# Self-attention schedule rework: paced maxima and projection steps, value products grouped by tile, the pair sum stored in the odd tile, and a shorter prologue run under the QKV phase

A Trainium2 kernel in raw Bass, reviewed for correctness before it was run.

## The reference

~~~python
import numpy as np
import jax
import jax.numpy as jnp
def _softmax(x, axis=-1):
    return jax.nn.softmax(x, axis=axis)
def _gelu(x):
    return jax.nn.gelu(x, approximate=True)
def _silu(x):
    return jax.nn.silu(x)
def _sigmoid(x):
    return jax.nn.sigmoid(x)
def _layernorm(x, axis=-1, eps=1e-05):
    m = jnp.mean(x, axis=axis, keepdims=True)
    v = jnp.var(x, axis=axis, keepdims=True)
    return (x - m) / jnp.sqrt(v + eps)
def _scatter_add(tgt, idx, src, axis=0):
    return tgt.at[idx].add(src)
def _segment_sum(src, seg, n):
    return jax.ops.segment_sum(src, seg, n)
kernel_name = 'mk_pixart_seq_d2_seqx_r2_33bc91'
def setup_inputs(seed: int=0):
    np.random.seed(seed)
    _w = jnp.asarray
    def _rec_inputs():
        import jax
        import jax.numpy as jnp
        _rk = jax.random.key(seed)
        x = -0.0003929 + 0.9999 * jax.random.normal(jax.random.fold_in(_rk, 1), (8, 512, 512), jnp.float32)
        _lenS = 512 - jax.random.randint(jax.random.fold_in(_rk, 7), (8,), 0, max(1, 512 // 4) + 1, jnp.int32)
        _lenS2 = 77 - jax.random.randint(jax.random.fold_in(_rk, 8), (8,), 0, max(1, 77 // 4) + 1, jnp.int32)
        _ctx_1024P = jax.random.normal(jax.random.fold_in(_rk, 11), (8, 16, 512), jnp.float32)
        _ctx_1024c = jax.random.dirichlet(jax.random.fold_in(_rk, 511), 0.3 * jnp.ones((16,), jnp.float32), (8, 77))
        _ctx_1024t = jnp.einsum('bsk,bkd->bsd', _ctx_1024c, _ctx_1024P)
        _ctx_1024t = _ctx_1024t * jax.lax.rsqrt(jnp.mean(jnp.square(_ctx_1024t)) + 1e-12) * 0.953939
        ctx_1024 = -1.39393e-06 + 0.999914 * (_ctx_1024t + 0.3 * jax.random.normal(jax.random.fold_in(_rk, 611), (8, 77, 512), jnp.float32))
        cond_1024 = -0.00920427 + 1.00102 * jax.random.normal(jax.random.fold_in(_rk, 12), (8, 512), jnp.float32)
        return (x, ctx_1024, cond_1024)
    x, ctx_1024, cond_1024 = _rec_inputs()
    def _L0_xcond_setup():
        import jax, jax.numpy as jnp
        import numpy as np
        EPS = 1e-05
        def _ada_ln(x, c, W_ss, b_ss):
            mu = jnp.mean(x, axis=-1, keepdims=True)
            var = jnp.mean((x - mu) ** 2, axis=-1, keepdims=True)
            h = (x - mu) / jnp.sqrt(var + EPS)
            ss = jax.nn.silu(c) @ W_ss + b_ss
            scale, bias = jnp.split(ss, 2, axis=-1)
            return (1.0 + scale)[:, None, :] * h + bias[:, None, :]
        key = jax.random.key(seed)
        ks = jax.random.split(key, 12)
        B, Lq, Lkv, H = (8, 1024, 256, 512)
        s = 0.02
        return {'x_q': jax.random.normal(ks[0], (B, Lq, H), jnp.float32), 'x_kv': jax.random.normal(ks[1], (B, Lkv, H), jnp.float32), 't_vec': jax.random.normal(ks[2], (B, H), jnp.float32), 'Wq': jax.random.normal(ks[3], (H, H), jnp.float32) * s, 'bq': jnp.zeros((H,), jnp.float32), 'Wkv': jax.random.normal(ks[4], (H, 2 * H), jnp.float32) * s, 'bkv': jnp.zeros((2 * H,), jnp.float32), 'Wp': jax.random.normal(ks[5], (H, H), jnp.float32) * s, 'bp': jnp.zeros((H,), jnp.float32), 'Wss_q': jax.random.normal(ks[6], (H, 2 * H), jnp.float32) * s, 'bss_q': jnp.zeros((2 * H,), jnp.float32), 'Wss_kv': jax.random.normal(ks[7], (H, 2 * H), jnp.float32) * s, 'bss_kv': jnp.zeros((2 * H,), jnp.float32)}
    _L0_xcond_all = _L0_xcond_setup()
    _L0_xcond_in = {k: v for k, v in _L0_xcond_all.items() if k in ('Wq', 'bq', 'Wkv', 'bkv', 'Wp', 'bp', 'Wss_q', 'bss_q', 'Wss_kv', 'bss_kv')}
    del _L0_xcond_all
    def _L1_xcond_setup():
        import jax, jax.numpy as jnp
        import numpy as np
        LN_EPS = 1e-06
        def _ln(x):
            mu = jnp.mean(x, axis=-1, keepdims=True)
            var = jnp.var(x, axis=-1, keepdims=True)
            return (x - mu) * jax.lax.rsqrt(var + LN_EPS)
        key = jax.random.key(seed)
        H, NH = (512, 16)
        B, N, S = (4, 512, 77)
        MLP = int(H * 4.0)
        ks = jax.random.split(key, 20)
        s = 1.0 / np.sqrt(H)
        return {'x': jax.random.normal(ks[0], (B, N, H), jnp.float32), 'c': jax.random.normal(ks[1], (B, H), jnp.float32), 'context': jax.random.normal(ks[2], (B, S, H), jnp.float32), 'W_mod': jax.random.normal(ks[3], (H, 6 * H), jnp.float32) * s, 'b_mod': jnp.zeros((6 * H,), jnp.float32), 'W_qkv': jax.random.normal(ks[4], (H, 3 * H), jnp.float32) * s, 'b_qkv': jnp.zeros((3 * H,), jnp.float32), 'W_proj': jax.random.normal(ks[5], (H, H), jnp.float32) * s, 'b_proj': jnp.zeros((H,), jnp.float32), 'W_qc': jax.random.normal(ks[6], (H, H), jnp.float32) * s, 'b_qc': jnp.zeros((H,), jnp.float32), 'W_kvc': jax.random.normal(ks[7], (H, 2 * H), jnp.float32) * s, 'b_kvc': jnp.zeros((2 * H,), jnp.float32), 'W_cproj': jax.random.normal(ks[8], (H, H), jnp.float32) * s, 'b_cproj': jnp.zeros((H,), jnp.float32), 'W_mlp1': jax.random.normal(ks[9], (H, MLP), jnp.float32) * s, 'b_mlp1': jnp.zeros((MLP,), jnp.float32), 'W_mlp2': jax.random.normal(ks[10], (MLP, H), jnp.float32) * (1.0 / np.sqrt(MLP)), 'b_mlp2': jnp.zeros((H,), jnp.float32)}
    _L1_xcond_all = _L1_xcond_setup()
    _L1_xcond_in = {k: v for k, v in _L1_xcond_all.items() if k in ('W_mod', 'b_mod', 'W_qkv', 'b_qkv', 'W_proj', 'b_proj', 'W_qc', 'b_qc', 'W_kvc', 'b_kvc', 'W_cproj', 'b_cproj', 'W_mlp1', 'b_mlp1', 'W_mlp2', 'b_mlp2')}
    del _L1_xcond_all
    return {'x': x, 'ctx_1024': ctx_1024, 'cond_1024': cond_1024, 'L0_xcond_Wq': _L0_xcond_in['Wq'], 'L0_xcond_bq': _L0_xcond_in['bq'], 'L0_xcond_Wkv': _L0_xcond_in['Wkv'], 'L0_xcond_bkv': _L0_xcond_in['bkv'], 'L0_xcond_Wp': _L0_xcond_in['Wp'], 'L0_xcond_bp': _L0_xcond_in['bp'], 'L0_xcond_Wss_q': _L0_xcond_in['Wss_q'], 'L0_xcond_bss_q': _L0_xcond_in['bss_q'], 'L0_xcond_Wss_kv': _L0_xcond_in['Wss_kv'], 'L0_xcond_bss_kv': _L0_xcond_in['bss_kv'], 'L1_xcond_W_mod': _L1_xcond_in['W_mod'], 'L1_xcond_b_mod': _L1_xcond_in['b_mod'], 'L1_xcond_W_qkv': _L1_xcond_in['W_qkv'], 'L1_xcond_b_qkv': _L1_xcond_in['b_qkv'], 'L1_xcond_W_proj': _L1_xcond_in['W_proj'], 'L1_xcond_b_proj': _L1_xcond_in['b_proj'], 'L1_xcond_W_qc': _L1_xcond_in['W_qc'], 'L1_xcond_b_qc': _L1_xcond_in['b_qc'], 'L1_xcond_W_kvc': _L1_xcond_in['W_kvc'], 'L1_xcond_b_kvc': _L1_xcond_in['b_kvc'], 'L1_xcond_W_cproj': _L1_xcond_in['W_cproj'], 'L1_xcond_b_cproj': _L1_xcond_in['b_cproj'], 'L1_xcond_W_mlp1': _L1_xcond_in['W_mlp1'], 'L1_xcond_b_mlp1': _L1_xcond_in['b_mlp1'], 'L1_xcond_W_mlp2': _L1_xcond_in['W_mlp2'], 'L1_xcond_b_mlp2': _L1_xcond_in['b_mlp2']}
def reference(x, ctx_1024, cond_1024, L0_xcond_Wq, L0_xcond_bq, L0_xcond_Wkv, L0_xcond_bkv, L0_xcond_Wp, L0_xcond_bp, L0_xcond_Wss_q, L0_xcond_bss_q, L0_xcond_Wss_kv, L0_xcond_bss_kv, L1_xcond_W_mod, L1_xcond_b_mod, L1_xcond_W_qkv, L1_xcond_b_qkv, L1_xcond_W_proj, L1_xcond_b_proj, L1_xcond_W_qc, L1_xcond_b_qc, L1_xcond_W_kvc, L1_xcond_b_kvc, L1_xcond_W_cproj, L1_xcond_b_cproj, L1_xcond_W_mlp1, L1_xcond_b_mlp1, L1_xcond_W_mlp2, L1_xcond_b_mlp2):
    import jax
    import jax.numpy as jnp
    def _L0_xcond_ref(x_q, x_kv, t_vec, Wq, bq, Wkv, bkv, Wp, bp, Wss_q, bss_q, Wss_kv, bss_kv):
        import jax, jax.numpy as jnp
        import numpy as np
        EPS = 1e-05
        def _ada_ln(x, c, W_ss, b_ss):
            mu = jnp.mean(x, axis=-1, keepdims=True)
            var = jnp.mean((x - mu) ** 2, axis=-1, keepdims=True)
            h = (x - mu) / jnp.sqrt(var + EPS)
            ss = jax.nn.silu(c) @ W_ss + b_ss
            scale, bias = jnp.split(ss, 2, axis=-1)
            return (1.0 + scale)[:, None, :] * h + bias[:, None, :]
        B, Lq, H = x_q.shape
        Lkv = x_kv.shape[1]
        nh = 16
        dh = H // nh
        xq = _ada_ln(x_q, t_vec, Wss_q, bss_q)
        xkv = _ada_ln(x_kv, t_vec, Wss_kv, bss_kv)
        q = (xq @ Wq + bq).reshape(B, Lq, nh, dh)
        kv = (xkv @ Wkv + bkv).reshape(B, Lkv, 2, nh, dh)
        k = kv[:, :, 0]
        v = kv[:, :, 1]
        scores = jnp.einsum('bqhd,bkhd->bhqk', q, k) / jnp.sqrt(jnp.float32(dh))
        attn = jax.nn.softmax(scores, axis=-1)
        out = jnp.einsum('bhqk,bkhd->bqhd', attn, v).reshape(B, Lq, H)
        return x_q + (out @ Wp + bp)
    def _L1_xcond_ref(x, c, context, W_mod, b_mod, W_qkv, b_qkv, W_proj, b_proj, W_qc, b_qc, W_kvc, b_kvc, W_cproj, b_cproj, W_mlp1, b_mlp1, W_mlp2, b_mlp2):
        import jax, jax.numpy as jnp
        import numpy as np
        LN_EPS = 1e-06
        def _ln(x):
            mu = jnp.mean(x, axis=-1, keepdims=True)
            var = jnp.var(x, axis=-1, keepdims=True)
            return (x - mu) * jax.lax.rsqrt(var + LN_EPS)
        B, N, H = x.shape
        NH = 16
        hd = H // NH
        scale = hd ** (-0.5)
        c_proj = jax.nn.silu(c) @ W_mod + b_mod
        shift_a, scale_a, gate_a, shift_m, scale_m, gate_m = jnp.split(c_proj, 6, axis=-1)
        def modulate(t, shift, sc):
            return t * (1 + sc[:, None]) + shift[:, None]
        x_norm = modulate(_ln(x), shift_a, scale_a)
        qkv = x_norm @ W_qkv + b_qkv
        q, k, v = jnp.split(qkv, 3, axis=-1)
        q = q.reshape(B, N, NH, hd).transpose(0, 2, 1, 3)
        k = k.reshape(B, N, NH, hd).transpose(0, 2, 1, 3)
        v = v.reshape(B, N, NH, hd).transpose(0, 2, 1, 3)
        attn_w = jax.nn.softmax(jnp.einsum('bhqd,bhkd->bhqk', q, k) * scale, axis=-1)
        attn_out = jnp.einsum('bhqk,bhkd->bhqd', attn_w, v)
        attn_out = attn_out.transpose(0, 2, 1, 3).reshape(B, N, H)
        attn_out = attn_out @ W_proj + b_proj
        x = x + gate_a[:, None] * attn_out
        S = context.shape[1]
        q_c = _ln(x) @ W_qc + b_qc
        kv_c = _ln(context) @ W_kvc + b_kvc
        k_c, v_c = jnp.split(kv_c, 2, axis=-1)
        q_c = q_c.reshape(B, N, NH, hd).transpose(0, 2, 1, 3)
        k_c = k_c.reshape(B, S, NH, hd).transpose(0, 2, 1, 3)
        v_c = v_c.reshape(B, S, NH, hd).transpose(0, 2, 1, 3)
        c_attn_w = jax.nn.softmax(jnp.einsum('bhqd,bhsd->bhqs', q_c, k_c) * scale, axis=-1)
        c_attn_out = jnp.einsum('bhqs,bhsd->bhqd', c_attn_w, v_c)
        c_attn_out = c_attn_out.transpose(0, 2, 1, 3).reshape(B, N, H)
        c_attn_out = c_attn_out @ W_cproj + b_cproj
        x = x + c_attn_out
        x_norm2 = modulate(_ln(x), shift_m, scale_m)
        h = jax.nn.gelu(x_norm2 @ W_mlp1 + b_mlp1)
        h = h @ W_mlp2 + b_mlp2
        x = x + gate_m[:, None] * h
        return x
    x = _L0_xcond_ref(x, ctx_1024, cond_1024, L0_xcond_Wq, L0_xcond_bq, L0_xcond_Wkv, L0_xcond_bkv, L0_xcond_Wp, L0_xcond_bp, L0_xcond_Wss_q, L0_xcond_bss_q, L0_xcond_Wss_kv, L0_xcond_bss_kv)
    x = _L1_xcond_ref(x, cond_1024, ctx_1024, L1_xcond_W_mod, L1_xcond_b_mod, L1_xcond_W_qkv, L1_xcond_b_qkv, L1_xcond_W_proj, L1_xcond_b_proj, L1_xcond_W_qc, L1_xcond_b_qc, L1_xcond_W_kvc, L1_xcond_b_kvc, L1_xcond_W_cproj, L1_xcond_b_cproj, L1_xcond_W_mlp1, L1_xcond_b_mlp1, L1_xcond_W_mlp2, L1_xcond_b_mlp2)
    return x
_drawn_inputs = setup_inputs
def setup_inputs(seed=0):
    import zlib
    import numpy as np
    out = dict(_drawn_inputs(seed))
    spreads = {'L0_xcond_bq': (0.0, 2.0),
     'L0_xcond_bkv': (0.0, 0.1),
     'L0_xcond_bp': (0.0, 0.1),
     'L0_xcond_bss_q': (0.0, 0.8),
     'L0_xcond_bss_kv': (0.0, 0.338),
     'L1_xcond_b_mod': (0.0, 0.1),
     'L1_xcond_b_qkv': (0.0, 0.1),
     'L1_xcond_b_proj': (0.0, 0.1),
     'L1_xcond_b_qc': (0.0, 0.51),
     'L1_xcond_b_kvc': (0.0, 0.1),
     'L1_xcond_b_cproj': (0.0, 0.1),
     'L1_xcond_b_mlp1': (0.0, 0.1),
     'L1_xcond_b_mlp2': (0.0, 0.1)}
    factors = {'L0_xcond_Wq': 7.39, 'L0_xcond_Wss_q': 8.0}
    for name, (base, spread) in spreads.items():
        noise = np.random.default_rng([zlib.crc32(name.encode()), seed]).standard_normal(out[name].shape)
        drawn = base * np.exp(spread * noise) if base else spread * noise
        out[name] = jnp.asarray(drawn.astype(out[name].dtype))
    for name, factor in factors.items():
        out[name] = (out[name] * factor).astype(out[name].dtype)
    return out
~~~

## The kernel before

This version passed the check below.

Parts that the change does not touch are left out, as marked.

~~~python
from contextlib import ExitStack
from dataclasses import dataclass
from concourse import mybir
F32 = mybir.dt.float32
F32R = mybir.dt.float32r
ALU = mybir.AluOpType
ACT = mybir.ActivationFunctionType
AX_X = mybir.AxisListType.X
P = 128
B, N, D = 8, 512, 512
S = 77
NH, HD = 16, 32
GH = P // HD
G = NH // GH
KC = D // P
NT = N // P
HID = 4 * D
JC = HID // P
SCALE = float(HD) ** -0.5
ST = 3 * HD
ST_MAX = ST + 2
CT = B * S
HALF = CT // 2
TT = -(-CT // P)
FULL = CT // P
SEQ = [(b, g) for b in range(B) for g in range(G)]
LAST = len(SEQ)
MODS = ["L0q_scale", "L0q_shift", "L0kv_scale", "L0kv_shift", "a_shift", "a_scale", "m_shift", "m_scale"]
SOURCES = [(f"L0{x}_{what}", f"L0_xcond_Wss_{x}", f"L0_bss_{x}", part)
# ... lines 30 to 32 left out
EARLY = 4
GATES = {"a_gate": 0, "m_gate": 1}
BIAS_COLS = [("L0_bq", D), ("L0_bkv", D), ("L1_b_qkv", 2 * D), ("L1_b_qc", D), ("L1_b_kvc", D), ("L1_b_mlp1", HID),
             ("L0_bss_q", 2 * D), ("L0_bss_kv", 2 * D), ("L1_b_mod", 6 * D), ("L1_b_proj", D), ("L1_b_mlp2", D)]
N_BIAS = sum(n for _, n in BIAS_COLS) // P
BIAS_AT = {name: sum(n for _, n in BIAS_COLS[:i]) // P for i, (name, _) in enumerate(BIAS_COLS)}
KB = 1024
WEIGHT_STAGE, NORM_X, SMALL, WIDE, PARTS, OUTS, S_AT = 0, 8 * KB, 16 * KB, 18592, 22688, 39072, 51360
A_AT = S_AT + 117 * KB + 512
ARENA = A_AT + 40 * KB + 192
A_X, A_O, A_WIDE, A_TURNED, A_ROWS, A_REST = A_AT, A_AT + 8 * KB, A_AT + 32 * KB, A_AT + 36 * KB, A_AT + 38 * KB, A_AT + 40 * KB
# ... lines 44 to 64 left out
class Turns:
    def __init__(self, banks, free):
        self.banks, self.free, self.given, self.of, self.before = list(banks), free, 0, {}, {}
    def take(self, key, freed_at):
# ... lines 69 to 72 left out
        return bk, before
def braid(*generators):
    left = [g for g in generators if g is not None]
    while left:
        for g in list(left):
            if next(g, StopIteration) is StopIteration:
                left.remove(g)
        if left:
            yield
def weave(*generators):
    for _ in braid(*generators):
        pass
def after(steps, generator):
    for _ in range(steps):
        yield
    yield from generator
def some(steps, generator):
    for _ in range(steps):
        next(generator, None)
        yield
def slowly(rounds, generator):
    for _ in generator:
        for _ in range(rounds):
            yield
def idle(steps):
    def quiet(*_):
        for _ in range(steps):
            yield
    return quiet
def nothing(*_):
    return None
def raw(ap):
    return ap.bitcast(F32)
class Program:
    def __init__(self, nc, a, out, ctx):
# ... lines 108 to 110 left out
        self.fence = ctx.enter_context(nc.sbuf_tensor("arena", [P, ARENA // 4], F32))
        self.bank = ctx.enter_context(nc.psum_tensor("banks", [P, 8, 512], F32))
# ... lines 113 to 143 left out
    def at(self, name, shape, offset, dt=F32):
        return self.nc.alloc_sbuf_tensor_at(name, shape, dt, offset=self.base + offset)
    def pair(self, name, shape, hi, lo):
        return self.at(f"{name}_hi", shape, hi, F32R), self.at(f"{name}_lo", shape, lo, F32R)
    def dram(self, name, shape):
        return self.nc.dram_tensor(name, shape, F32, kind="Internal").ap()
    def ring(self, *banks):
        return Turns(banks, self.banks_free)
    def count(self, name, n, by=1):
        if name not in self.sems:
            self.sems[name], self.totals[name] = self.ctx.enter_context(self.nc.semaphore(name)), 0
# ... lines 155 to 162 left out
class Weights:
    AHEAD = 3
# ... lines 165 to 168 left out
    def add(self, w, rows, cols, hi, lo, *freed_at):
        self.pieces.append((w, rows, cols, hi, lo, freed_at))
        return len(self.pieces) - 1
    def columns(self, w, m, pair, at, *freed_at):
        hi, lo = (t[:, :, at * P:(at + 1) * P] for t in pair)
        return self.add(w, (0, w.shape[0] // P), (m * P, (m + 1) * P), hi, lo, *freed_at)
    def chunk(self, w, c, pair, *freed_at):
        hi, lo = (t[:, c:c + 1, :] for t in pair)
        return self.add(w, (c, c + 1), (0, w.shape[1]), hi, lo, *freed_at)
# ... lines 178 to 196 left out
    def split_lo(self, e, dve, p):
        _, _, _, hi, lo, _ = self.pieces[p]
        dve.wait_ge(*self.staged(p))
        dve.wait_ge(*self.hi(p))
        e.tensor_tensor(lo, self.view(p), raw(hi), ALU.subtract).then_inc(self.lo.sem, 1)
class Norm:
    STEPS, HEAD = 1 + NT + 1 + NT + KC, 1 + NT + 1 + NT
# ... lines 204 to 228 left out
    def vector(self, e, dve, b):
# ... lines 230 to 247 left out
        for c in range(KC):
            i = b * KC + c
            dve.wait_ge(*self.hi(i))
            wide = k.wides[k.wide_turns.of[self, i]][:] if self.mods else k.bank[:, self.ring(b).of[self, i], :]
            e.tensor_tensor(xl[:, c, :], wide, raw(xh[:, c, :]), ALU.subtract).then_inc(self.lo.sem, 1)
            yield
    def gpsimd(self, e, pool, b):
# ... lines 255 to 304 left out
def product(e, out_ap, pairs, chunk_ready=None, at_once=3):
# ... lines 306 to 312 left out
    return mm
def whole(generator):
    while True:
        try:
# ... lines 317 to 333 left out
class Prepare:
# ... lines 335 to 407 left out
    def all_stored(self, l):
        j = 1 - l
        return [self.k_stored[j](w) for w in (4, 5, 6, 7)], [self.v_stored[j](t) for t in (3, 4)]
    def run(self, s, following):
        def splits(l, first, n):
            for i in range(first, first + n):
# ... lines 414 to 433 left out
    def sync(self, e, sp):
        k = self.k
        def load_modulation(i):
# ... lines 437 to 439 left out
            for c in range(KC):
                e.dma_start(self.mod_weights(i)[:, c, :], k.a[wname][c * P:(c + 1) * P, part * D:(part + 1) * D]).then_inc(
                    self.mod_loaded[i % 2].sem, 16)
        def begin():
# ... lines 444 to 464 left out
        def split(p):
            if p:
                self.w.stage(e, sp, p + Weights.AHEAD)
        def keys(j):
            yield from self.store_keys(e, sp, j) if j else idle(2 * G)()
        def values(j):
            yield from self.store_values(e, sp, j) if j else idle(TT)()
        return PrepareSteps(begin, modulation=modulation, split=split, keys=keys, values=values)
    def store_keys(self, e, q, j):
        k, l = self.k, 1 - j
        for g in range(G):
            for h in range(2):
# ... lines 477 to 479 left out
                e.dma_start(k.k_ctx[l][:, g * P:(g + 1) * P, h * HALF:(h + 1) * HALF].rearrange("s p t -> p s t"),
                            raw(self.kst[(2 * g + h) % 4][:])).then_inc(self.k_stored[j].sem(2 * g + h), 16)
                yield
    def store_values(self, e, q, j):
# ... lines 484 to 489 left out
    def gpsimd(self, e, pool):
# ... lines 491 to 503 left out
        def turn(j):
# ... lines 505 to 511 left out
            for _ in range(1 + TT + KC):
                yield
        def keys(j):
            yield from idle(2 * G)() if j else self.store_keys(e, pool, j)
        def values(j):
            yield from idle(TT)() if j else self.store_values(e, pool, j)
        return PrepareSteps(begin, gates=gates, turn=turn, keys=keys, values=values)
    def vector(self, e, dve):
# ... lines 520 to 584 left out
        def parts(j):
            xh, xl = self.parts
            for c in range(KC):
                dve.wait_ge(*self.t_hi(j * KC + c))
                e.tensor_tensor(xl[:, c, :], self.xT[j][:, c, :], raw(xh[:, c, :]), ALU.subtract).then_inc(self.t_lo.sem, 1)
                yield
        def keys(j):
            bcol = BIAS_AT[("L0_bkv", "L1_b_kvc")[1 - j]]
            for w in range(2 * G):
# ... lines 594 to 599 left out
                e.scalar_tensor_tensor(tile[:, 1, :], k.bank[:, self.results.of["key", i], 0:HALF], k.bias_cols[:, col:col + 1],
                                       raw(tile[:, 0, :]), ALU.add, ALU.subtract).then_inc(self.k_lo.sem, 1)
                yield
        def values(j):
# ... lines 604 to 775 left out
class CrossAttention:
    LEAD, MAX, ROWS = 4, 3, 2
    HEADS_KEPT = 6
# ... lines 779 to 806 left out
    def place(self):
# ... lines 808 to 816 left out
        self.w_p = k.pair(f"{name}_w_p", [P, KC, D], s_at(at["w_p"]), s_at(at["w_p"] + 8))
    def set_freed(self, parts, q, keys, diagonals, v, bias, p, o, wide, rows, x, context, negated=()):
        self.freed_parts, self.freed_q, self.freed_p, self.freed_v, self.freed_bias = parts, q, p, v, bias
        self.freed_keys, self.freed_diagonals = keys, diagonals
# ... lines 821 to 830 left out
    def add_projection_weights(self, *freed):
        self.wp_at = len(self.w.pieces)
        for c in range(KC):
            self.w.chunk(self.wp, c, self.w_p, *freed)
    def run(self, s, following, beside=None):
        turning = {}
        def quarter(n):
# ... lines 838 to 927 left out
    def sync(self, e, sp):
# ... lines 929 to 931 left out
        def load_keys(b):
# ... lines 933 to 941 left out
            for r, s in ((0, 0), (1, 0), (2, 1)):
                e.dma_start(raw(self.keys[b % 2][r * HD:(r + 1) * HD, :, :]), src[s]).then_inc(self.k_loaded.sem(b), 16)
        def load_diagonals(b):
            if b == 0:
# ... lines 946 to 952 left out
            for h in range(GH):
                for s in range(2):
                    e.dma_start(raw(self.diagonals[b % 2][h * HD:(h + 1) * HD, :, s, h * S:(h + 1) * S]), src[h, :, :, s]).then_inc(
                        self.d_loaded.sem(b), 16)
        def load_values(b):
# ... lines 958 to 962 left out
            if b >= 2:
                sp.wait_ge(*self.av((b - 2) * G + G - 1))
            e.dma_start(self.v[b % 2][:], v_src[b]).then_inc(self.v_loaded.sem(b), 16)
        def load_base(b):
# ... lines 967 to 975 left out
        def query(n):
# ... lines 977 to 980 left out
            sp.wait_ge(*self.q_lo(n))
            e.dma_start(q_parts[b, g].rearrange("s f t -> f s t"), raw(k.outs[n % 2][:])).then_inc(self.q_stored.sem(n), 16)
            yield
        def fetch(n):
# ... lines 985 to 994 left out
            yield
        def max_rows(n):
            sp.wait_ge(*self.row_hi(n))
            sp.wait_ge(*self.row_lo(n))
            for w in range(2):
                e.dma_start(raw(self.q[n % 4][ST + w:ST + w + 1].rearrange("a h (t q) -> a (h t) q", q=P)),
                            raw(k.mr[n % 2][:, w, :])).then_inc(self.rows_put.sem(n), 16)
            yield
        def project(b):
# ... lines 1004 to 1011 left out
    def gpsimd(self, e, pool):
# ... lines 1013 to 1019 left out
        def load_diagonals(b):
            if b < 2:
                for done in self.freed_diagonals[b]:
                    pool.wait_ge(*done)
                e.memset(raw(self.diagonals[b][:]), 0.0).then_inc(self.diagonal_zeros.sem, 1)
        return ContextSteps(load_diagonals=load_diagonals, add_base=add_base,
                            turn=lambda b: self.norm.gpsimd(e, pool, b))
    def vector(self, e, dve):
        k = self.k
        def ones(b):
            for done in self.freed_keys[b]:
                dve.wait_ge(*done)
            e.memset(raw(self.keys[b][ST:ST_MAX]), 1.0).then_inc(self.key_ones.sem, 1)
        def query(n):
            b, g = SEQ[n]
# ... lines 1035 to 1039 left out
            e.scalar_tensor_tensor(out[:, 1, :], k.bank[:, self.query_ring(n).of["query", n], :], k.bias_cols[:, col:col + 1],
                                   raw(out[:, 0, :]), ALU.add, ALU.subtract).then_inc(self.q_lo.sem, 1)
            yield
        def maxima(n):
            if n >= 2:
                dve.wait_ge(*self.rows_turned(n - 2))
# ... lines 1046 to 1048 left out
            for t in range(NT):
# ... lines 1050 to 1055 left out
                yield
        def max_rows(n):
            bk = self.max_banks.of["rows", n]
            dve.wait_ge(*self.row_hi(n))
            e.tensor_tensor(k.mr[n % 2][:, 1, :], k.bank[0:GH * NT, bk, 0:P], raw(k.mr[n % 2][:, 0, :]),
                            ALU.subtract).then_inc(self.row_lo.sem, 1)
            yield
        def finish(n):
            b, g = SEQ[n]
            yield
            dve.wait_ge(*self.summed(n))
            e.transpose(k.turned[:], k.bank[:, self.pairs.of["sums", n], :]).then_inc(self.sums_turned.sem, 1)
            yield
# ... lines 1069 to 1082 left out
            dve.wait_ge(*self.heads_hi(n))
            e.tensor_tensor(o[:, 1, :], w[:], raw(o[:, 0, :]), ALU.subtract).then_inc(self.heads_lo.sem, 1)
        def project(b):
            for t in range(NT):
# ... lines 1087 to 1098 left out
    def tensor(self, e, pe):
        k = self.k
        (qh, ql), (ph, pl) = self.w_q, self.w_p
        def query(n):
# ... lines 1103 to 1112 left out
            yield
        def maxima(n):
            b, g = SEQ[n]
            pe.wait_ge(*self.q_lo(n))
            pe.wait_ge(*self.d_loaded(b))
            out, diagonals = k.outs[n % 2], self.diagonals[b % 2]
            for t in range(NT):
# ... lines 1120 to 1125 left out
                yield
        def max_rows(n):
            bk, before = self.max_banks.take(("rows", n), self.row_lo(n))
            if before:
# ... lines 1130 to 1132 left out
            yield
        def attend(n):
            b, g = SEQ[n]
            pe.wait_ge(*self.q_stacked(n))
            pe.wait_ge(*self.rows_put(n))
            pe.wait_ge(*self.k_loaded(b))
            pe.wait_ge(*self.key_ones(min(b, 1)))
            for h in range(GH):
                i = n * GH + h
# ... lines 1142 to 1147 left out
                if h == 0 and n > 0:
                    values(n - 1)
        def values(n):
            b, g = SEQ[n]
            bk, before = self.pairs.take(("heads", n), self.heads_copied(n))
# ... lines 1153 to 1156 left out
            for h in range(GH):
                mm = e.matmul(k.bank[h * HD:(h + 1) * HD, bk, :], self.v[b % 2][:, (g * GH + h) * HD:(g * GH + h + 1) * HD],
                              self.p[:, (n * GH + h) % self.HEADS_KEPT, :], start=True, stop=True)
            mm.then_inc(self.av.sem, 1)
            bk, before = self.pairs.take(("sums", n), self.sums_turned(n))
            if before:
                pe.wait_ge(*before)
            for h in range(GH):
                mm = e.matmul(k.bank[h * HD:(h + 1) * HD, bk, :], k.ones[0:S, :], self.p[:, (n * GH + h) % self.HEADS_KEPT, :],
                              start=True, stop=True)
            mm.then_inc(self.summed.sem, 1)
        def project(b):
            for t in range(NT):
# ... lines 1170 to 1181 left out
    def scalar(self, e, act):
# ... lines 1183 to 1185 left out
        def query(n):
# ... lines 1187 to 1198 left out
            yield
        def max_rows(n):
            act.wait_ge(*self.rows_turned(n))
            if n >= 2:
# ... lines 1203 to 1208 left out
            yield
        def attend(n):
            for h in range(GH):
                i = n * GH + h
                if i >= self.HEADS_KEPT:
                    act.wait_ge(*self.summed((i - self.HEADS_KEPT) // GH))
                else:
                    for done in self.freed_p:
# ... lines 1217 to 1220 left out
                yield
        def finish(n):
            b, g = SEQ[n]
            act.wait_ge(*self.av(n))
            if n >= 2:
                act.wait_ge(*self.heads_lo(n - 2))
# ... lines 1227 to 1249 left out
class Qkv:
    STEPS_AT = {1: 2, 2: 2, 3: 1, 4: 2, 5: 2, 7: 1}
# ... lines 1252 to 1273 left out
    def run(self, s, following):
# ... lines 1275 to 1277 left out
                s.split(self.w_at + m)
                yield
        def loading(b):
            turning = s.turn(b) if b < B else iter(())
            next(turning, None)
            return turning
        yield from braid(s.turn(0), after(Norm.HEAD, splits()))
        turning = loading(1)
        for b in range(B):
            for m in range(2 * G):
                if b == 0:
                    s.split(self.w_at + G + m)
                s.product(b, m)
                for _ in range(self.STEPS_AT.get(m, 0)):
                    next(turning, None)
                if b >= B - 3:
                    weave(some(2 if b == B - 1 else 1, following))
                elif b == B - 4 and m == G:
                    next(following)
                yield
            for t in range(NT):
                s.value(b, t)
                next(turning, None)
                if b >= B - 3:
                    weave(some(2 if b == B - 1 else 1, following))
                yield
            weave(turning)
            turning = loading(b + 2)
            if B - 6 < b < B - 3:
                next(following)
    def sync(self, e, sp):
        k = self.k
        def begin():
            for done in self.freed_bias:
                sp.wait_ge(*done)
            e.dma_start(self.bias_tile[:], k.a["L1_xcond_b_qkv"][2 * D:3 * D].partition_broadcast(P)).then_inc(self.bias_loaded.sem, 16)
        def product(b, m):
            i = b * 2 * G + m
            sp.wait_ge(*self.hi(i))
            sp.wait_ge(*self.lo(i))
            dst = k.q_parts["self"] if m < G else k.k_self
            e.dma_start(dst[b, m % G].rearrange("s f t -> f s t"), raw(k.outs[self.slot(i)][:])).then_inc(self.stored.sem(i), 16)
        def value(b, t):
            i = b * NT + t
# ... lines 1322 to 1326 left out
    def vector(self, e, dve):
        k = self.k
        def product(b, m):
# ... lines 1330 to 1332 left out
            e.scalar_tensor_tensor(o[:, 1, :], k.bank[:, self.proj.of["qk", i], :], k.bias_cols[:, col:col + 1],
                                   raw(o[:, 0, :]), ALU.add, ALU.subtract).then_inc(self.lo.sem, 1)
        def value(b, t):
            i = b * NT + t
# ... lines 1337 to 1387 left out
    split: object = nothing
    fetch: object = nothing
    load_values: object = nothing
    load_base: object = nothing
    add_base: object = nothing
    maxima: object = idle(GH * NT)
    max_rows: object = idle(1)
    attend: object = idle(GH * NT)
    finish: object = idle(6)
    project: object = idle(4 * NT)
    values: object = nothing
    sum_pair: object = nothing
class SelfAttention:
    FETCH, MAX, ROWS = 3, 2, 1
    AHEAD = (1, 5, 4, 8, 6)
    def __init__(self, k, w, x_in, x_out, wp):
        self.k, self.w, self.x_in, self.x_out, self.wp = k, w, x_in, x_out, wp
        n, c = LAST, k.count
        self.key_ones = c("vector_self_key_ones", 4)
        self.q_fetched, self.k_fetched = k.slots("self_query_stack", 4, n, 3), k.slots("self_key_stack", 4, n, 3)
        self.v_loaded = k.slots("self_values", 3, n)
        self.smax, self.negmax = c("tensor_scores_for_max", n * GH * NT), c("vector_negated_maxima", n * GH * NT)
        self.rows_turned = c("tensor_turned_maxima", n)
        self.row_hi, self.row_lo = c("scalar_max_row_hi", n), c("vector_max_row_lo", n)
        self.rows_put = k.slots("self_max_rows", 4, n, 2)
        self.score, self.exp = c("tensor_scores_by_key", n * NT * GH), c("scalar_exponentials", n * NT * GH)
        self.av, self.summed = c("tensor_value_sums", n * NT), c("tensor_exponential_sums", n * 2)
        self.paired = c("pool_exponential_pairs", (n * 2 - 1) * GH)
        self.heads_copied, self.heads_hi = c("scalar_heads_float32", n), c("scalar_heads_hi", n)
        self.sums_turned, self.inverted = c("vector_sums_turned", n), c("vector_reciprocals", n)
        self.spread, self.normalised = c("vector_reciprocals_spread", n), c("vector_normalised_heads", n)
# ... lines 1419 to 1427 left out
        self.p = [k.at(f"self_exponentials{i}", [P, GH, N], s_at(at)) for i, at in enumerate((32, 40, 64, 72))]
        self.w_p = k.pair("self_w_p", [P, KC, D], s_at(96), s_at(104))
        self.v = [k.at(f"self_values{i}", [P, NT, P], at) for i, at in enumerate((s_at(114), s_at(112), OUTS + 8 * KB))]
        self.gated_rows = k.at("self_gated_rows", [P, D], OUTS + 10 * KB)
        self.gate = k.at("self_gate_and_bias", [P, 2, D], WIDE)
    def add_weights(self, *freed):
        self.wp_at = len(self.w.pieces)
        for c in range(KC):
            self.w.chunk(self.wp, c, self.w_p, *freed)
    def set_freed(self, stack, p, v, gated, gate, gates_stored, qk_stored, v_stored, o, wide, rows, negated, x):
        self.freed_stack, self.freed_p, self.freed_v, self.freed_gated = stack, p, v, gated
        self.freed_gate, self.gates_stored, self.qk_stored, self.v_stored = gate, gates_stored, qk_stored, v_stored
        self.freed_o, self.freed_wide, self.freed_rows, self.freed_negated, self.freed_x = o, wide, rows, negated, x
    def project_ring(self, b):
        return self.products if b < B - 1 else self.last_products
    def finish_steps(self, n):
        return 15 if n < LAST - 1 else 6
    def run(self, s, following):
        for n in range(self.FETCH):
            s.fetch(n)
            if n == self.FETCH - 1:
                s.load_values(0)
            yield
        yield from s.maxima(0)
        yield from braid(s.maxima(1), after(4, s.max_rows(0)))
        yield from braid(s.maxima(2), after(4, s.max_rows(1)))
        for n, (b, g) in enumerate(SEQ):
            if n < G:
                s.split(self.wp_at + n)
            if n + 1 < LAST:
                s.load_values(n + 1)
            if n + self.FETCH < LAST:
                s.fetch(n + self.FETCH)
            side = []
            if g == 1 and b > 0:
                s.add_base(b - 1)
                projecting = s.project(b - 1)
            if g > 0 and b > 0:
                tiles = (0, 1, 2, 1)[g]
                part = after(4 if g == 1 else 0, some(tiles * 4, projecting))
                side += [part] * tiles
            if n >= LAST - len(self.AHEAD):
                side.append(some(self.AHEAD[n - LAST], following))
            yield from braid(s.attend(n), s.finish(n - 1) if n else None, s.maxima(n + self.MAX) if 0 < n < LAST - self.MAX else None,
                             after(2, s.max_rows(n + self.ROWS)) if 0 < n < LAST - self.ROWS else None, *side)
            if g == 0 and b > 0:
                s.load_base(b - 1)
        s.values(LAST - 1, NT - 1)
        s.sum_pair(LAST - 1, 1)
        s.load_base(B - 1)
        yield from braid(s.finish(LAST - 1), some(6, following))
        s.add_base(B - 1)
        yield from braid(s.project(B - 1), some(9, following))
    def sync(self, e, sp):
        k = self.k
        def load_values(n):
            b, g = SEQ[n]
            if n >= 3:
                sp.wait_ge(*self.av((n - 3) * NT + NT - 1))
            else:
                for done in self.freed_v[n]:
                    sp.wait_ge(*done)
            for done in self.v_stored(b):
# ... lines 1491 to 1502 left out
        def fetch(n):
# ... lines 1504 to 1514 left out
            for r, s in enumerate((0, 0, 1)):
                e.dma_start(raw(self.keys[n % 4][r * HD:(r + 1) * HD, :, :]), k.k_self[b, g, s].rearrange(
                    "(h p) t -> p h t", p=HD)).then_inc(self.k_fetched.sem(n), 16)
        def max_rows(n):
            sp.wait_ge(*self.row_hi(n))
            sp.wait_ge(*self.row_lo(n))
            for w in range(2):
                e.dma_start(raw(self.q[n % 4][ST + w:ST + w + 1].rearrange("a h (t q) -> a (h t) q", q=P)),
                            raw(k.mr[n % 2][:, w, :])).then_inc(self.rows_put.sem(n), 16)
            yield
        def project(b):
# ... lines 1526 to 1532 left out
    def gpsimd(self, e, pool):
        k = self.k
        def add_base(b):
            pool.wait_ge(*self.x_loaded(b))
            pool.wait_ge(*self.gate_loaded(b))
            for t in range(NT):
                e.tensor_tensor(k.x[:, t, :], k.x[:, t, :], self.gate[:, 1, :], ALU.add).then_inc(self.based.sem, 1)
        def attend(n):
            for kt in range(NT):
                for h in range(GH):
                    yield
                    if h == 1:
                        if kt:
                            values(n, kt - 1)
                        elif n:
                            values(n - 1, NT - 1)
        def values(n, kt):
            if kt % 2 == 0 or (n, kt) == (LAST - 1, NT - 1):
                return
            pool.wait_ge(*self.exp((n * NT + kt) * GH + GH - 1))
            pool.wait_ge(*self.av(n * NT + kt - 1))
            for h in range(GH):
                e.tensor_tensor(self.p[kt - 1][:, h, :], self.p[kt - 1][:, h, :], self.p[kt][:, h, :],
                                ALU.add).then_inc(self.paired.sem, 1)
        def project(b):
            for t in range(NT):
                i = b * NT + t
                for _ in range(3):
                    yield
                pool.wait_ge(*self.gated(i))
                pool.wait_ge(*self.based(i))
                e.tensor_tensor(k.x[:, t, :], self.gated_rows[:], k.x[:, t, :], ALU.add).then_inc(self.added.sem, 1)
                yield
        return SelfSteps(add_base=add_base, attend=attend, project=project, values=values)
    def vector(self, e, dve):
        k = self.k
        def fetch(n):
            if n >= 4:
                return
            for done in self.freed_stack[n]:
                dve.wait_ge(*done)
            e.memset(raw(self.keys[n][ST:ST_MAX]), 1.0).then_inc(self.key_ones.sem, 1)
        def maxima(n):
            if n >= 2:
                dve.wait_ge(*self.rows_turned(n - 2))
            else:
                for done in self.freed_negated:
                    dve.wait_ge(*done)
            for t in range(NT):
                for h in range(GH):
                    i = (n * NT + t) * GH + h
                    dve.wait_ge(*self.smax(i))
                    e.tensor_reduce(k.nm[n % 2][:, h * NT + t:h * NT + t + 1], k.bank[:, self.max_banks.of["max", i], :],
                                    AX_X, ALU.max, negate=True).then_inc(self.negmax.sem, 1)
                    yield
        def max_rows(n):
            dve.wait_ge(*self.row_hi(n))
            e.tensor_tensor(k.mr[n % 2][:, 1, :], k.bank[0:GH * NT, self.max_banks.of["rows", n], 0:P],
                            raw(k.mr[n % 2][:, 0, :]), ALU.subtract).then_inc(self.row_lo.sem, 1)
            yield
        def finish(n):
            for _ in range(self.finish_steps(n) - 5):
                yield
            dve.wait_ge(*self.summed(2 * n + 1))
            e.transpose(k.turned[:], k.bank[:, self.sums.of["sums", n], :]).then_inc(self.sums_turned.sem, 1)
            yield
# ... lines 1599 to 1612 left out
            dve.wait_ge(*self.heads_hi(n))
            e.tensor_tensor(o[:, 1, :], w[:], raw(o[:, 0, :]), ALU.subtract).then_inc(self.heads_lo.sem, 1)
        def project(b):
            for t in range(NT):
# ... lines 1617 to 1631 left out
    def tensor(self, e, pe):
        k = self.k
        ph, pl = self.w_p
        def maxima(n):
            pe.wait_ge(*self.q_fetched(n))
            pe.wait_ge(*self.k_fetched(n))
            for t in range(NT):
                for h in range(GH):
# ... lines 1640 to 1645 left out
                    yield
        def max_rows(n):
            bk, before = self.max_banks.take(("rows", n), self.row_lo(n))
            if before:
                pe.wait_ge(*before)
            pe.wait_ge(*self.negmax(n * GH * NT + GH * NT - 1))
            e.transpose(k.bank[0:GH * NT, bk, 0:P], k.nm[n % 2][:], k.ident[:]).then_inc(self.rows_turned.sem, 1)
            yield
        def attend(n):
            pe.wait_ge(*self.rows_put(n))
            pe.wait_ge(*self.key_ones(min(n, 3)))
            for kt in range(NT):
                for h in range(GH):
                    i = (n * NT + kt) * GH + h
                    bk, before = self.scores.take(("score", i), self.exp(i))
                    if before:
                        pe.wait_ge(*before)
                    e.matmul(k.bank[:, bk, :], self.keys[n % 4][0:ST_MAX, h, kt * P:(kt + 1) * P],
                             self.q[n % 4][0:ST_MAX, h, :], start=True, stop=True).then_inc(self.score.sem, 1)
                    yield
                    if h == 1:
                        if kt:
                            values(n, kt - 1)
                        elif n:
                            values(n - 1, NT - 1)
        def values(n, kt):
            if kt == 3:
                sum_pair(n, 0)
            if kt == 1 and n > 0:
                sum_pair(n - 1, 1)
            if kt == 0:
                bk, before = self.heads.take(("heads", n), self.heads_copied(n))
                if before:
                    pe.wait_ge(*before)
            bk = self.heads.of["heads", n]
            pe.wait_ge(*self.exp((n * NT + kt) * GH + GH - 1))
            pe.wait_ge(*self.v_loaded(n))
            for h in range(GH):
                mm = e.matmul(k.bank[h * HD:(h + 1) * HD, bk, :], self.v[n % 3][:, kt, h * HD:(h + 1) * HD],
                              self.p[kt][:, h, :], start=kt == 0, stop=kt == NT - 1)
            mm.then_inc(self.av.sem, 1)
        def sum_pair(n, j):
            if j == 0:
                _, before = self.sums.take(("sums", n), self.sums_turned(n))
                if before:
                    pe.wait_ge(*before)
            bk = self.sums.of["sums", n]
            paired = 2 * n + j < 2 * LAST - 1
            if paired:
                tiles = (2 * j,)
            else:
                pe.wait_ge(*self.exp((n * NT + NT - 1) * GH + GH - 1))
                tiles = (2 * j, 2 * j + 1)
            for kt in tiles:
                for h in range(GH):
                    if paired:
                        pe.wait_ge(*self.paired((2 * n + j) * GH + h))
                    mm = e.matmul(k.bank[h * HD:(h + 1) * HD, bk, :], k.ones[:], self.p[kt][:, h, :],
                                  start=kt == 0, stop=kt == tiles[-1] and j == 1)
            mm.then_inc(self.summed.sem, 1)
        def project(b):
            for t in range(NT):
                i, r = b * NT + t, slice(t * P, (t + 1) * P)
                pe.wait_ge(*self.heads_lo(b * G + G - 1))
                pe.wait_ge(*self.w.ready(self.wp_at + KC - 1))
                bk, before = self.project_ring(b).take(("project", i), self.gated(i))
                if before:
                    pe.wait_ge(*before)
                o = [k.o[(b * G + c) % 6] for c in range(KC)]
                mm = yield from product(e, k.bank[:, bk, :], [(o[c][:, 0, r], o[c][:, 1, r], ph[:, c, :], pl[:, c, :]) for c in range(KC)])
                mm.then_inc(self.projected.sem, 1)
                yield
        return SelfSteps(maxima=maxima, max_rows=max_rows, attend=attend, project=project, values=values, sum_pair=sum_pair)
    def scalar(self, e, act):
        k = self.k
        def max_rows(n):
            act.wait_ge(*self.rows_turned(n))
            if n >= 2:
                act.wait_ge(*self.rows_put(n - 2))
            else:
                for done in self.freed_rows:
                    act.wait_ge(*done)
            e.activation(k.mr[n % 2][:, 0, :], k.bank[0:GH * NT, self.max_banks.of["rows", n], 0:P],
                         ACT.Copy).then_inc(self.row_hi.sem, 1)
            yield
        def attend(n):
            for kt in range(NT):
                if n > 0:
                    act.wait_ge(*self.paired((2 * (n - 1) + kt // 2) * GH + GH - 1))
                    act.wait_ge(*(self.av((n - 1) * NT + kt) if kt % 2 else self.summed(2 * (n - 1) + kt // 2)))
                else:
                    for done in self.freed_p[kt // 2]:
                        act.wait_ge(*done)
                for h in range(GH):
                    i = (n * NT + kt) * GH + h
                    act.wait_ge(*self.score(i))
                    e.activation(self.p[kt][:, h, :], k.bank[:, self.scores.of["score", i], :], ACT.Exp,
                                 scale=SCALE).then_inc(self.exp.sem, 1)
                    yield
        def finish(n):
            yield
            yield
            act.wait_ge(*self.av(n * NT + NT - 1))
            if n >= 2:
                act.wait_ge(*self.heads_lo(n - 2))
            else:
                for done in self.freed_wide:
                    act.wait_ge(*done)
            e.copy(k.o_wide[n % 2][:], k.bank[:, self.heads.of["heads", n], :]).then_inc(self.heads_copied.sem, 1)
            for _ in range(self.finish_steps(n) - 3):
                yield
# ... lines 1757 to 1774 left out
class Mlp:
    LAG = 3
    UP_AHEAD = 3
# ... lines 1778 to 1883 left out
    def vector(self, e, dve):
        k = self.k
        def up(b, j):
            i = b * JC + j
            h = k.outs[self.hidden_slot(i)]
            dve.wait_ge(*self.hi(i))
            e.tensor_tensor(h[:, 1, :], k.wides[k.wide_turns.of["up", i]][:], raw(h[:, 0, :]), ALU.subtract).then_inc(self.lo.sem, 1)
        def residual(b):
            for t in range(NT):
# ... lines 1893 to 1965 left out
class Whole:
    PIECES = 4 * G + 2 * (G + KC) + 3 * G + KC + 2 * JC
# ... lines 1968 to 2078 left out
_INS = ["x", "ctx_1024", "cond_1024"] + ["L0_xcond_" + n for n in (
# ... lines 2080 to 2082 left out
def kernel(**inputs):
# ... lines 2084 to 2089 left out
    for name in _INS:
        v = _np.ascontiguousarray(inputs[name])
        arrays[f"in_{name}"] = v
        args[name] = nc.dram_tensor(f"in_{name}", v.shape, _mybir.dt.from_np(v.dtype), kind="ExternalInput").ap()
    out = nc.dram_tensor("out", (B, N, D), F32, kind="ExternalOutput").ap()
# ... lines 2095 to 2098 left out
~~~

## The change

The change spreads the self-attention work more evenly over the sixteen rounds of each head group. Maxima and projection steps follow per-group pace tables, and outside group 0 the value products run two key tiles at a time. The pool engine now adds each even exponential tile into the odd one, so the scalar engine can refill the even tile head by head as soon as the pool has read it. The third set of maxima leaves the prologue, so fewer look-ahead steps run under the QKV phase, and the fourth ones-row memset is issued one trip later.

~~~diff
--- before.py
+++ after.py
@@ -88,8 +88,13 @@
     yield from generator
 def some(steps, generator):
     for _ in range(steps):
         next(generator, None)
+        yield
+def paced(counts, generator):
+    for count in counts:
+        for _ in range(count):
+            next(generator, None)
         yield
 def slowly(rounds, generator):
     for _ in generator:
         for _ in range(rounds):
@@ -1289,22 +1294,22 @@
                     s.split(self.w_at + G + m)
                 s.product(b, m)
                 for _ in range(self.STEPS_AT.get(m, 0)):
                     next(turning, None)
-                if b >= B - 3:
-                    weave(some(2 if b == B - 1 else 1, following))
-                elif b == B - 4 and m == G:
+                if b >= B - 2:
+                    weave(some(b - B + 3, following))
+                elif b == B - 3 and m == G:
                     next(following)
                 yield
             for t in range(NT):
                 s.value(b, t)
                 next(turning, None)
-                if b >= B - 3:
-                    weave(some(2 if b == B - 1 else 1, following))
+                if b >= B - 2:
+                    next(following)
                 yield
             weave(turning)
             turning = loading(b + 2)
-            if B - 6 < b < B - 3:
+            if B - 5 < b < B - 2:
                 next(following)
     def sync(self, e, sp):
         k = self.k
         def begin():
@@ -1399,8 +1404,10 @@
     sum_pair: object = nothing
 class SelfAttention:
     FETCH, MAX, ROWS = 3, 2, 1
     AHEAD = (1, 5, 4, 8, 6)
+    PROJECT_STEPS = ((0,) * 16, (0, 0, 0, 1) * 4, (0, 0, 1, 1) * 4, (0, 0, 0, 1, 0, 0, 0, 1, 0, 0, 1, 1, 0, 0, 0, 0))
+    MAXIMA_STEPS = ((0, 1, 1, 2) * 2 + (1,) * 8, (1,) * 16, (1,) * 16, (1,) * 16)
     def __init__(self, k, w, x_in, x_out, wp):
         self.k, self.w, self.x_in, self.x_out, self.wp = k, w, x_in, x_out, wp
         n, c = LAST, k.count
         self.key_ones = c("vector_self_key_ones", 4)
@@ -1439,8 +1446,13 @@
         self.freed_gate, self.gates_stored, self.qk_stored, self.v_stored = gate, gates_stored, qk_stored, v_stored
         self.freed_o, self.freed_wide, self.freed_rows, self.freed_negated, self.freed_x = o, wide, rows, negated, x
     def project_ring(self, b):
         return self.products if b < B - 1 else self.last_products
+    def values_at(self, n, kt):
+        alone, before = SEQ[n][1] == 0, SEQ[n - 1][1] == 0
+        if kt == 0:
+            return ([(n - 1, 3)] if before else [(n - 1, 2), (n - 1, 3)]) if n else []
+        return ([(n, 0)], [(n, 1)], [(n, 2)])[kt - 1] if alone else ([], [(n, 0), (n, 1)], [])[kt - 1]
     def finish_steps(self, n):
         return 15 if n < LAST - 1 else 6
     def run(self, s, following):
         for n in range(self.FETCH):
@@ -1449,9 +1461,8 @@
                 s.load_values(0)
             yield
         yield from s.maxima(0)
         yield from braid(s.maxima(1), after(4, s.max_rows(0)))
-        yield from braid(s.maxima(2), after(4, s.max_rows(1)))
         for n, (b, g) in enumerate(SEQ):
             if n < G:
                 s.split(self.wp_at + n)
             if n + 1 < LAST:
@@ -1462,18 +1473,18 @@
             if g == 1 and b > 0:
                 s.add_base(b - 1)
                 projecting = s.project(b - 1)
             if g > 0 and b > 0:
-                tiles = (0, 1, 2, 1)[g]
-                part = after(4 if g == 1 else 0, some(tiles * 4, projecting))
-                side += [part] * tiles
+                side.append(paced(self.PROJECT_STEPS[g], projecting))
             if n >= LAST - len(self.AHEAD):
                 side.append(some(self.AHEAD[n - LAST], following))
-            yield from braid(s.attend(n), s.finish(n - 1) if n else None, s.maxima(n + self.MAX) if 0 < n < LAST - self.MAX else None,
-                             after(2, s.max_rows(n + self.ROWS)) if 0 < n < LAST - self.ROWS else None, *side)
+            asking = paced(self.MAXIMA_STEPS[g], s.maxima(n + self.MAX)) if n < LAST - self.MAX else None
+            yield from braid(s.attend(n), s.finish(n - 1) if n else None, asking,
+                             after(2, s.max_rows(n + self.ROWS)) if n < LAST - self.ROWS else None, *side)
             if g == 0 and b > 0:
                 s.load_base(b - 1)
-        s.values(LAST - 1, NT - 1)
+        for kt in (NT - 2, NT - 1):
+            s.values(LAST - 1, kt)
         s.sum_pair(LAST - 1, 1)
         s.load_base(B - 1)
         yield from braid(s.finish(LAST - 1), some(6, following))
         s.add_base(B - 1)
@@ -1549,11 +1560,11 @@
         def values(n, kt):
             if kt % 2 == 0 or (n, kt) == (LAST - 1, NT - 1):
                 return
             pool.wait_ge(*self.exp((n * NT + kt) * GH + GH - 1))
-            pool.wait_ge(*self.av(n * NT + kt - 1))
+            pool.wait_ge(*self.av(n * NT + kt))
             for h in range(GH):
-                e.tensor_tensor(self.p[kt - 1][:, h, :], self.p[kt - 1][:, h, :], self.p[kt][:, h, :],
+                e.tensor_tensor(self.p[kt][:, h, :], self.p[kt][:, h, :], self.p[kt - 1][:, h, :],
                                 ALU.add).then_inc(self.paired.sem, 1)
         def project(b):
             for t in range(NT):
                 i = b * NT + t
@@ -1566,13 +1577,14 @@
         return SelfSteps(add_base=add_base, attend=attend, project=project, values=values)
     def vector(self, e, dve):
         k = self.k
         def fetch(n):
-            if n >= 4:
+            if n == 3 or n > 4:
                 return
-            for done in self.freed_stack[n]:
+            i = min(n, 3)
+            for done in self.freed_stack[i]:
                 dve.wait_ge(*done)
-            e.memset(raw(self.keys[n][ST:ST_MAX]), 1.0).then_inc(self.key_ones.sem, 1)
+            e.memset(raw(self.keys[i][ST:ST_MAX]), 1.0).then_inc(self.key_ones.sem, 1)
         def maxima(n):
             if n >= 2:
                 dve.wait_ge(*self.rows_turned(n - 2))
             else:
@@ -1663,12 +1675,10 @@
                     e.matmul(k.bank[:, bk, :], self.keys[n % 4][0:ST_MAX, h, kt * P:(kt + 1) * P],
                              self.q[n % 4][0:ST_MAX, h, :], start=True, stop=True).then_inc(self.score.sem, 1)
                     yield
                     if h == 1:
-                        if kt:
-                            values(n, kt - 1)
-                        elif n:
-                            values(n - 1, NT - 1)
+                        for tile in self.values_at(n, kt):
+                            values(*tile)
         def values(n, kt):
             if kt == 3:
                 sum_pair(n, 0)
             if kt == 1 and n > 0:
@@ -1691,18 +1701,18 @@
                     pe.wait_ge(*before)
             bk = self.sums.of["sums", n]
             paired = 2 * n + j < 2 * LAST - 1
             if paired:
-                tiles = (2 * j,)
+                tiles = (2 * j + 1,)
             else:
                 pe.wait_ge(*self.exp((n * NT + NT - 1) * GH + GH - 1))
                 tiles = (2 * j, 2 * j + 1)
             for kt in tiles:
                 for h in range(GH):
                     if paired:
                         pe.wait_ge(*self.paired((2 * n + j) * GH + h))
                     mm = e.matmul(k.bank[h * HD:(h + 1) * HD, bk, :], k.ones[:], self.p[kt][:, h, :],
-                                  start=kt == 0, stop=kt == tiles[-1] and j == 1)
+                                  start=j == 0, stop=kt == tiles[-1] and j == 1)
             mm.then_inc(self.summed.sem, 1)
         def project(b):
             for t in range(NT):
                 i, r = b * NT + t, slice(t * P, (t + 1) * P)
@@ -1729,16 +1739,18 @@
                          ACT.Copy).then_inc(self.row_hi.sem, 1)
             yield
         def attend(n):
             for kt in range(NT):
+                pair = 2 * (n - 1) + kt // 2
                 if n > 0:
-                    act.wait_ge(*self.paired((2 * (n - 1) + kt // 2) * GH + GH - 1))
-                    act.wait_ge(*(self.av((n - 1) * NT + kt) if kt % 2 else self.summed(2 * (n - 1) + kt // 2)))
+                    act.wait_ge(*(self.summed(pair) if kt % 2 else self.av((n - 1) * NT + kt)))
                 else:
                     for done in self.freed_p[kt // 2]:
                         act.wait_ge(*done)
                 for h in range(GH):
                     i = (n * NT + kt) * GH + h
+                    if n > 0 and kt % 2 == 0:
+                        act.wait_ge(*self.paired(pair * GH + h))
                     act.wait_ge(*self.score(i))
                     e.activation(self.p[kt][:, h, :], k.bank[:, self.scores.of["score", i], :], ACT.Exp,
                                  scale=SCALE).then_inc(self.exp.sem, 1)
                     yield
~~~

## The check

The check is the build for the chip, then a run in the instruction-level simulator with its race detector on. The run must end, and the outputs must be finite and agree with the reference within bounds. The ways it can end:

A. it passes
B. a data race: two accesses to the same memory (SBUF, PSUM or DRAM) that nothing orders, a PSUM bank conflict among them
C. a semaphore race: a wait that different increments can meet, or an increment or clear that is not ordered with a wait and can change what the wait sees
D. deadlock or hang: instructions wait on each other for ever, whether the build finds the cycle, the simulator stops, or the run times out
E. NaN or inf turns up in an output or on the way
F. wrong values: finite, but they differ from the reference by more than the check allows
G. a read of memory that was never written or still holds another tile's data, or an access out of bounds
H. the build refuses the kernel: no space, an operand or instruction that the hardware rules do not allow, or a check of the builder such as low-precision accumulation
I. the chip stops the program with an error

## The review, before the run

**Step counts.** The prologue now yields 3 + 16 + 16 = 35 times. `Qkv.run` advances it 2 (`B - 5 < b < B - 2`) + 1 (`b == B - 3 and m == G`) + 8 + 16 (products) + 4 + 4 (values) = 35. Each row of `MAXIMA_STEPS` has length 16 and sum 16. `PROJECT_STEPS` sums to 0, 4, 8, 4, which is the 16 steps of `project`. No work sits behind the last yield of the `maxima` and `project` bodies shown.

**Value tiles.** `values_at` gives group 0 tiles 0, 1, 2 in its own trip and tile 3 in the next. Other groups get 0 and 1 at kt=2, then 2 and 3 at the next trip's kt=0. The loop over `(NT - 2, NT - 1)` finishes the last group. Every tile is issued once and in order, so `start=kt == 0` and the `av` numbering hold.

**Exponential tiles.**
- Pool writes `p[kt]` (odd) after `av(n * NT + kt)`, so PE has read both tiles of the pair.
- PE sums the odd tile behind `paired((2 * n + j) * GH + h)`, head by head.
- ACT refills an even tile after `av((n - 1) * NT + kt)` and `paired(pair * GH + h)`, which cover the PE and pool readers of that head.
- ACT refills an odd tile after `summed(pair)`. That follows all four pool writes and, in PE order, the value product.
- The unpaired last pair sums tiles 2 and 3 directly. Pool returns for it, so the `paired` total stays (2·32 − 1)·4.

**Accumulation.** A paired j=0 has one tile with `start=True`, and j=1 adds with `start=False`. The last j=1 adds two tiles. Each head has its own 32-partition quadrant. The Trainium skill's PSUM page says a starting matmul clears written-bits per bank and quadrant, so heads do not clear one another. The next `sums.take` waits for `sums_turned`.

**Deadlock, by round of trip n.**
- Round 3: PE runs value tile 3 of n−1, preceded by `sum_pair(n-1, 0)`, whose pool adds were issued in round 11 of trip n−1. Pool then adds the second pair. ACT copies the heads behind the same `av`.
- Round 5: ACT's kt=1 needs `summed(2(n-1))`, issued by PE in round 3.
- Round 9: ACT's kt=2 needs the round-3 `av` and pool adds.
- Round 11: PE runs `sum_pair(n-1, 1)` inside `values(n, 1)`. DVE's `finish` waits for it in round 11, after its ten yields.
- Round 13: ACT's kt=3 needs that sum.

Every wait points to an earlier round or earlier in the same round. Two maxima in one round (g=0) only need older `negmax` or the round-3 `row_lo`.

**Maxima and stacks.** `maxima(n+2)` needs `rows_turned(n)`, issued in trip n−1 or, for n=0, in the prologue. `keys[3]` gets its ones at `fetch(4)` in trip 1. Its first reader of those rows is `attend(3)`, behind `key_ones(3)`. The increments remain four, from fetches 0, 1, 2 and 4.

**Projection against the six `k.o` slots.** The last tile of `project(b-1)` ends in round 12 of group 3. The finish that reuses its slot passes ACT's yields to round 15 and writes later. ACT has by then waited for a score issued after that projection.

**Least trust.** Projection groups now stay open over many rounds: rounds 4 to 12 in the last trip, where the following phase advances in rounds 1 to 6. If that phase took the `products` bank there, PE would wait on `gated` for its own unfinished product. The following phase's rings are not shown. The old schedule also overlapped the two, in rounds 1 to 3, and group 3's maxima banks are idle by then, so a conflict is unlikely. The release lists of the `p` tiles are hidden too, but the final `summed` still covers every reader.

**Numerics.** The pair add is the same fp32 sum with its operands swapped.

Chances: A 86%, B 4%, C 1%, D 6%, E 0.5%, F 1%, G 0.5%, H 0.5%, I 0.5%.

Forecast: A

## The result

The version passed the check. It also gave the right result on a Trainium2 chip.

## Which parts matter

Each of these was run through the same check:

- the change without its part at lines 1466 to 1574 (from `tiles = (0, 1, 2, 1)[g]`) of the kernel before: deadlocked ("DeadlockException: Deadlock detected! / simulate(): machine quiescent with 6 timeline(s) still parked — deadlock: /   core 0 I-15608: parked on SemWait { wait: SyncWait { sync_type: semaphore, id: 194, ant_name: Some("tensor_scores_by_key"), wait_mode: sem_ge_imm, wait_value: Some(145), wait_reg: None }, receive_overhead_ns: 8 }")

## Why

The check passed. The one run with a part left out bears on one of the risky places, the issue of maxima and row maxima. The rest is argument from the code.

**Maxima and row maxima.** The change deletes `yield from braid(s.maxima(2), after(4, s.max_rows(1)))` from the prologue. It makes up for this by dropping `0 < n` from both conditions in the loop. Trip 0 then issues `maxima(2)` and `max_rows(1)`. With bounds `n < LAST - self.MAX` and `n < LAST - self.ROWS`, indices 0 to 31 are each issued once.

In the run without lines 1466 to 1574 the deletion stayed and the loop conditions went back. Nothing then issues `max_rows(1)`.
- PE's order is the prologue, trip 0, then trip 1, which opens with `attend(1)` and `pe.wait_ge(*self.rows_put(1))`.
- The holder is the DMA of `max_rows(1)` on SP, which is not in the program.
- The slot is one of four. Its next use would be `max_rows(5)`, whose transpose stands later in PE's own order than `attend(1)`.
- ACT in trip 1 can pass `av` and `paired`, which come from trip 0, and then stops at `act.wait_ge(*self.score(i))` with i = 16. PE never issues that score.

The message shows a wait for 145 on `tensor_scores_by_key`. `count` keeps a total per name. If cross-attention used the same name before, its 32·4 = 128 scores give 128 + 16 + 1 = 145, the first score of trip 1. Counted from zero, 145 = 9·16 + 1 would be trip 9, which PE could not reach. The name's earlier use is an inference. The other five parked timelines are not printed.

**Sum in the odd tile.** Pool overwrites `p[kt]` behind `pool.wait_ge(*self.av(n * NT + kt))`, so the value product of both tiles has finished. PE sums `tiles = (2 * j + 1,)` behind `paired`, per head. Keeping the old wait for `kt - 1` would let pool overwrite the odd tile while PE may still read it (not run).

**Refill by ACT.** An even tile waits for `av`, which follows PE's read, and for `paired(pair * GH + h)`, which follows pool's read of that head. An odd tile waits for `summed(pair)`, which follows pool's writes and comes after the value product in PE order. If the two branches were exchanged, ACT would meet `summed(pair)` at the even tile, before the odd tile of the same pair, so PE's sum would still be ordered before the odd tile's next exponentials (not run).

**Accumulation flag.** A paired sum with j = 0 now starts at kt = 1, so `start=kt == 0` would never be true for it. `start=j == 0` restores the reset; the old form would add onto what earlier matmuls left in that bank where the written-bits are set (not run).

**Last group.** SEQ[31] has g = 3, so its own trip issues tiles 0 and 1 only. The loop over `(NT - 2, NT - 1)` supplies tiles 2 and 3. The old single call would skip tile 2 (the run with a part left out had it, but stopped before reaching it).

**Step counts.** The prologue yields 3 + 16 + 16 = 35, and the QKV phase advances it 2 + 1 + 8 + 4 + 16 + 4 = 35.

**Not settled.** The run left out several parts at once: pacing of the maxima and the projections, pool's operands and wait, the final value loop and the memset. The missing row maxima stop the machine first, so it does not test any of those. No run shows whether the pace tables are needed or merely faster.

## On a chip

The run on the chip gave the right result, so nothing is left open for that run. In general a simulator pass leaves timing open: the Trainium skill's SBUF page says a VectorE instruction with two SBUF inputs, if it starts first, blocks a GpSimd instruction that reads SBUF until it finishes, which can delay pool's pair additions, but by the code their order rests on semaphores and not on time.

## The review in hindsight

The forecast was right. The deciding steps were the tile table, which ordered pool's write after `av(n * NT + kt)` and ACT's refills after `paired` or `summed`, and the round-by-round order of the sums.

The place that the one run shows to be fatal got a single line: "`maxima(n+2)` needs `rows_turned(n)`, issued in trip n−1 or, for n=0, in the prologue." It is correct, and it implies that `max_rows(1)` runs in trip 0. But the review did not set the deleted prologue line beside the dropped `0 < n`, nor count that indices 0 to 31 are each issued once. It counted yields, and yields would also come out at 35 with the loop conditions left as they were.

The place named as least trusted, the projection banks against the following phase, gave no trouble in the check. No run shown separates it.

## What to carry to other kernels

When a software pipeline's prologue is shortened, list which index each trip issues for every stage, and check that the loop's first trips supply what the prologue no longer does. One missing producer can leave the consumer waiting for ever, as in the run with a part left out. The first parked wait printed may be a step removed from the cause, so follow it from the waiter to the engine that should have incremented it, and check whether the semaphore's count may start above zero.
